# A change to a kernel

A Trainium2 kernel in raw Bass. Each change is traced through the code before it is run; then its result is given, and at the end why.

## The inputs

From the reference program:

~~~python
kernel_name = 'mk_conv_attn_hybrid_d2_conv_nhwc256_r4_6891e7'
~~~

The reference program's inputs, by name, type and shape:

~~~text
x: float32 [32, 16, 16, 64]
L0_conv_w_q: float32 [1, 1, 64, 256]
L0_conv_w_k: float32 [1, 1, 64, 256]
L0_conv_w_v: float32 [1, 1, 64, 256]
L0_conv_w_local: float32 [3, 3, 256, 256]
L0_conv_b_local: float32 [256]
L0_conv_w_out: float32 [1, 1, 256, 64]
L0_conv_b_out: float32 [64]
L1_attn_gamma: float32 [64]
L1_attn_beta: float32 [64]
L1_attn_Wq: float32 [64, 256]
L1_attn_Wk: float32 [64, 256]
L1_attn_Wv: float32 [64, 256]
L1_attn_Wg: float32 [64, 256]
L1_attn_bg: float32 [256]
L1_attn_Wo: float32 [256, 64]
L1_attn_bo: float32 [64]
L1_ffn_router_w: float32 [8, 64]
L1_ffn_w1: float32 [8, 682, 64]
L1_ffn_w2: float32 [8, 64, 682]
L1_ffn_w3: float32 [8, 682, 64]
~~~

## The kernel

This version passes the check below. Parts that the changes do not touch are left out, as marked.

~~~python
from contextlib import ExitStack
import concourse.bass as bass
from concourse import mybir
F32 = mybir.dt.float32
F32R = mybir.dt.float32r
ALU = mybir.AluOpType
ACT = mybir.ActivationFunctionType
AX = mybir.AxisListType
P = 128
BATCH, SIDE, C = 32, 16, 64
L = SIDE * SIDE
TOK = BATCH * L
TILES = TOK // P
HEADS, D = 8, 32
# ... lines 15 to 20 left out
    def __init__(self, engine, sem, per=0):
        self.engine, self.sem, self.per = engine, sem, per
        self.base, self.n = 0, 0
    def round(self, i):
        assert self.per == 0 or self.n in (0, self.per), (self.n, self.per)
        self.base, self.n = i * self.per, 0
# ... lines 27 to 31 left out
    def then(self, ins):
        self.did(ins)
        self.settle()
class Shared:
    pass
def allocate(nc, ctx):
    def sb(name, shape, dt=F32):
        return ctx.enter_context(nc.sbuf_tensor(name, shape, dt))
    s = Shared()
    s.ident = sb("ident", [P, P])
    s.x1 = sb("residual", [P, TILES, C])
# ... lines 43 to 45 left out
def constants(nc, s, sem):
    done, filled = sem("constants_done"), sem("constants_filled")
    with nc.Block() as block:
        @block.gpsimd
        def _(eng):
            eng.memset(s.ident[:, :], 0.0).then_inc(filled, 1)
            eng.wait_ge(filled, 1)
            eng.affine_select(out=s.ident[:, :], in_=s.ident[:, :], compare_op=ALU.not_equal, fill=1.0,
                              base=0, pattern=[[-1, P]], channel_multiplier=1).then_inc(done, 1)
            eng.memset(s.mean_of_group[:, :], 1.0 / (2 * L)).then_inc(done, 1)
            eng.memset(s.fold[:, :], 0.0).then_inc(filled, 1)
            for half in range(2):
                eng.wait_ge(filled, 2 + half)
                eng.affine_select(out=s.fold[:, :], in_=s.fold[:, :], compare_op=ALU.not_equal, fill=1.0,
                                  base=-half * C, pattern=[[-1, C]], channel_multiplier=1).then_inc(filled, 1)
            eng.wait_ge(filled, 4)
            eng.wait_ge(done, 2)
def conv_weights(nc, ctx, s, a, sem):
    def sb(name, shape, dt=F32):
        return ctx.enter_context(nc.sbuf_tensor(name, shape, dt))
# ... lines 66 to 69 left out
    with ExitStack() as own:
        def tmp(name, shape, dt=F32):
            return own.enter_context(nc.sbuf_tensor(name, shape, dt))
# ... lines 73 to 83 left out
        loads, local_in, w_turned, wT_ready = sem("conv_w_loads"), sem("conv_local_loads"), sem("conv_w_turned"), sem("conv_wT_ready")
# ... lines 85 to 88 left out
        with nc.Block() as block:
            @block.sync
            def _(eng):
                for dst, src in ((wq, a["L0_conv_w_q"]), (wk, a["L0_conv_w_k"]), (wv, a["L0_conv_w_v"])):
                    eng.dma_start(dst[:, :], src.rearrange("a b c n -> (a b c) n")).then_inc(loads, 16)
                eng.dma_start(wout[:, :, :], a["L0_conv_w_out"].rearrange("a b (k p) n -> p (a b k) n", p=P)).then_inc(loads, 16)
                for k in range(2):
                    eng.dma_start(b_local[:, k:k + 1], a["L0_conv_b_local"][k * P:(k + 1) * P].rearrange("(p o) -> p o", o=1)).then_inc(loads, 16)
                eng.dma_start(b_out[:, :], a["L0_conv_b_out"].rearrange("(p o) -> p o", o=1)).then_inc(loads, 16)
# ... lines 98 to 106 left out
            def _(eng):
                eng.wait_ge(loads, 16 * n_loads)
# ... lines 109 to 113 left out
                for h in range(HEADS):
                    k, r = divmod(h, 4)
                    rows = slice(D * r, D * r + D)
# ... lines 117 to 157 left out
            def _(eng):
                for t in range(TAPS):
                    eng.wait_ge(taps_done, t + 1)
                    eng.tensor_copy(tapT[:, t], psB[:, t % 2, 0:2 * P].rearrange("p (b e) -> p b e", b=2)).then_inc(tap_free, 1)
                eng.memset(s.conv_bias[:, :], 0.0).then_inc(dve_did, 1)
                eng.wait_ge(weff_done, 2)
                eng.wait_ge(dve_did, 1)
                eng.tensor_tensor(s.conv_bias[0:C, :], psB[0:C, 1, 256:257], b_out[:, :], ALU.add).then_inc(dve_did, 1)
                eng.tensor_copy(tap[:, 0:8, :], psB[:, 0, :].rearrange("p (t c) -> p t c", c=C)).then_inc(weff_copied, 1)
                eng.tensor_copy(tap[:, 8, :], psB[:, 1, 0:C]).then_inc(weff_copied, 1)
                eng.wait_ge(act_did, 2 * HEADS + 1)
                eng.tensor_tensor(s.tap_w[:, :, 1, :], tap[:, :, :], s.tap_w[:, :, 0, :].bitcast(F32), ALU.subtract).then_inc(dve_did, 1)
def group_norm(nc, s, sem):
    with ExitStack() as own:
        def tmp(name, shape, dt=F32):
            return own.enter_context(nc.sbuf_tensor(name, shape, dt))
# ... lines 174 to 181 left out
        per = BATCH // PARTS
# ... lines 183 to 189 left out
        with nc.Block() as block:
            @block.tensor
            def _(eng):
                eng.wait_ge(x_in, 16 * 2 * WIN)
                for k, t in enumerate((x, sq)):
                    for q in range(PARTS):
                        if k == 1:
                            eng.wait_ge(squares, 1)
                        for h in range(2):
                            first = 2 * q * per + h
                            last = eng.matmul(ps[:, k, q, :], s.mean_of_group[:, :], t[:, first:2 * (q + 1) * per:2, :],
                                              start=(h == 0), stop=(h == 1))
                        last.then_inc(sums, 1)
            @block.scalar
            def _(eng):
                eng.wait_ge(centered, 2)
                eng.activation(sq[:, :, :], x[:, :, :], ACT.Square).then_inc(squares, 1)
                eng.wait_ge(var_ready, 1)
                eng.activation(fix[:, :, :], var[:, :, :], ACT.Sqrt).then_inc(roots, 1)
            @block.vector
            def _(eng):
# ... lines 211 to 224 left out
                eng.tensor_scalar(var[:, :, :], var[:, :, :], 1e-5, None, ALU.add).then_inc(var_ready, 1)
# ... lines 226 to 228 left out
                for h in range(2):
                    eng.tensor_tensor(half(s.xn, h), half(x, h), spread(rstd), ALU.mult).then_inc(normed, 1)
# ... lines 231 to 235 left out
def conv_attention(nc, s, a, sem):
    with ExitStack() as own:
        def tmp(name, shape, dt=F32):
            return own.enter_context(nc.sbuf_tensor(name, shape, dt))
# ... lines 240 to 253 left out
        def bank(name):
            return own.enter_context(nc.psum_tensor(name, [P, 512], F32))
# ... lines 256 to 258 left out
        conv_n, evict_n, zero_n = sem("conv_done_n"), sem("evicted_n"), sem("border_zero")
# ... lines 260 to 275 left out
        def rows(half):
            return slice(half * C, (half + 1) * C)
        with nc.Block() as block:
            @block.sync
            def _(eng):
                x = a["x"].rearrange("b (h4 r) c e -> b (h4 r c) e", r=1).rearrange("b (g q) e -> q b g e", q=4)
                for q in range(4):
                    eng.dma_start(s.x1[q * BATCH:(q + 1) * BATCH, :, :], x[q]).then_inc(s.x1_in, 16)
                def stage(n, par):
                    wait(eng, turned_n, n - 1)
                    eng.dma_start(staged[par][:, :, :], s.xn[:, bass.ds(2 * n, 2), :]).then_inc(staged_n[par], 16)
                def body(n, par, pair):
                    if there(n + 2):
                        stage(n + 2, par)
                stage(0, 0)
                stage(1, 1)
                images(eng, body)
            @block.gpsimd
            def _(eng):
                for i in range(W2):
                    eng.memset(xp[i][:, :, :].bitcast(F32), 0.0).then_inc(zero_n, 1)
                eng.memset(one[:, :], 1.0).then_inc(zero_n, 1)
                eng.wait_ge(zero_n, W2 + 1)
# ... lines 299 to 302 left out
                def padded(n, par):
                    eng.wait_ge(xw_n, n + 1)
                    wait(eng, conv_n, n - 1)
                    for t in range(2):
                        eng.tensor_tensor(interior(par, t), squares(par, t),
                                          one[:, 0:1].unsqueeze(2).unsqueeze(3).to_broadcast([P, WIN, 2, WIN]), ALU.mult).then_inc(hi_n, 1)
# ... lines 309 to 312 left out
                def normalize(n, e):
# ... lines 314 to 316 left out
                    eng.tensor_tensor(probs[e][:, :, :], shifted[e][:, :, :],
                                      rden[e][:, :].unsqueeze(2).to_broadcast([P, HEADS, WTOK]), ALU.mult).then_inc(prob_n, 1)
# ... lines 319 to 410 left out
            def _(eng):
                def windows(n, par):
# ... lines 413 to 415 left out
                    eng.activation(xw[par][:, :, :], ps_x[:, 0:L].rearrange("p (w j) -> p w j", w=4), ACT.Copy).then_inc(xw_n, 1)
# ... lines 417 to 431 left out
                def evict(n):
                    eng.wait_ge(o_n, n + 1)
                    eng.activation(s.conv[:, bass.ds(n * L, L)], ps_c[:, 0:L], ACT.Identity, bias=s.conv_bias[:, 0:1]).then_inc(evict_n, 1)
# ... lines 435 to 454 left out
            def _(eng):
# ... lines 456 to 465 left out
                def maximum(n, e):
                    eng.wait_ge(s_n, n + 1)
                    eng.tensor_reduce(mx[e][:, :], scores(e), AX.X, ALU.max).then_inc(max_n, 1)
                def shift(n, e):
                    eng.wait_ge(max_n, 2 * n + e + 1)
                    wait(eng, prob_n, 2 * n + e - 1)
                    eng.tensor_tensor(shifted[e][:, :, :], scores(e),
                                      mx[e][:, :].unsqueeze(2).to_broadcast([P, HEADS, WTOK]), ALU.subtract).then_inc(sub_n, 1)
                def sums(n, e):
                    eng.wait_ge(exp_n, 2 * n + e + 1)
                    eng.tensor_reduce(den[e][:, :], shifted[e][:, :, :], AX.X, ALU.add).then_inc(den_n, 1)
# ... lines 477 to 495 left out
def axial_weights(nc, s, a, sem):
    with ExitStack() as own:
        def tmp(name, shape, dt=F32):
            return own.enter_context(nc.sbuf_tensor(name, shape, dt))
        raw = tmp("proj_raw", [P, 4, HC])
        loads, kept, scaled, split_n = sem("proj_loads"), sem("kept_loads"), sem("proj_scaled"), sem("proj_split")
        with nc.Block() as block:
            @block.sync
            def _(eng):
                for i, n in enumerate(("q", "k", "g", "v")):
                    for half in range(2):
                        eng.dma_start(raw[half * C:(half + 1) * C, i, :], a[f"L1_attn_W{n}"]).then_inc(loads, 16)
                eng.dma_start(s.wo[:, :, :], a["L1_attn_Wo"].rearrange("(k p) n -> p k n", p=P)).then_inc(kept, 16)
                eng.dma_start(s.bo[:, :], a["L1_attn_bo"].partition_broadcast(P)).then_inc(kept, 16)
                for k in range(2):
                    eng.dma_start(s.bg[:, k:k + 1], a["L1_attn_bg"][k * P:(k + 1) * P].rearrange("(p o) -> p o", o=1)).then_inc(kept, 16)
                eng.dma_start(s.gamma[:, :], a["L1_attn_gamma"].partition_broadcast(P)).then_inc(kept, 16)
                eng.dma_start(s.beta[:, :], a["L1_attn_beta"].partition_broadcast(P)).then_inc(kept, 16)
                eng.wait_ge(kept, 16 * 6)
                eng.wait_ge(s.x1_in, 16 * 4)
            @block.scalar
            def _(eng):
                eng.wait_ge(scaled, 1)
                eng.activation(s.proj[0][:, :, :], raw[:, :, :], ACT.Copy).then_inc(split_n, 1)
            @block.vector
            def _(eng):
                eng.wait_ge(loads, 16 * 8)
                eng.tensor_scalar(raw[:, 0, :], raw[:, 0, :], D ** -0.5 * L ** -0.5, None, ALU.mult).then_inc(scaled, 1)
                eng.wait_ge(split_n, 1)
                eng.tensor_tensor(s.proj[1][:, :, :], raw[:, :, :], s.proj[0][:, :, :].bitcast(F32), ALU.subtract).then_inc(split_n, 1)
# ... lines 526 to 530 left out
QUARTERS = 4
QTILES = TILES // QUARTERS
def sym(n):
    return not isinstance(n, int)
def wait(eng, semaphore, n):
    if sym(n) or n > 0:
        eng.wait_ge(semaphore, n)
# ... lines 538 to 543 left out
def ln_center(eng, mine, b, center_n):
    mine.then(eng.tensor_reduce(b.sum[:, :], b.x[:, :, :], AX.X, ALU.add))
    mine.then(eng.tensor_scalar(b.sum[:, :], b.sum[:, :], 1.0 / C, None, ALU.mult))
    eng.tensor_tensor(b.xc[:, :, :], b.x[:, :, :], b.sum[:, :].unsqueeze(2).to_broadcast([P, PAIR, C]), ALU.subtract).then_inc(center_n, 1)
def ln_variance(eng, mine, b, sq_n, sq_wait, var_n):
# ... lines 549 to 551 left out
    eng.tensor_scalar(b.var[:, :], b.var[:, :], (1 + eps) / C, eps * eps, ALU.mult, ALU.add).then_inc(var_n, 1)
# ... lines 553 to 566 left out
def axial_scores(nc, s, sem):
    with ExitStack() as own:
        def tmp(name, shape, dt=F32):
            return own.enter_context(nc.sbuf_tensor(name, shape, dt))
# ... lines 571 to 579 left out
        def bank(name):
            return own.enter_context(nc.psum_tensor(name, [P, 512], F32))
# ... lines 582 to 587 left out
        qk_n, q_c, k_c, moved_n, att_n, zero_n = (sem("ax_qk_n"), sem("ax_q_copied"), sem("ax_k_copied"),
# ... lines 589 to 598 left out
        with nc.Block() as block:
            @block.gpsimd
            def _(eng):
                eng.memset(zero[:, :], 0.0).then_inc(zero_n, 1)
                eng.memset(s.att_w[:, :, :], 0.0).then_inc(zero_n, 1)
                eng.wait_ge(zero_n, 2)
                by_position = s.conv[:, :].rearrange("p (s l) -> p l s", l=L)
                def keep(m):
                    eng.wait_ge(res_n, m + 1)
                    eng.tensor_copy(s.x1[:, bass.ds(m * PAIR, PAIR), :], b.x[:, :, :]).then_inc(kept_n, 1)
                def body(m, par, half, norms, projects):
                    if norms:
                        wait(eng, f_n, m - 1)
                        eng.tensor_copy(staged[par][:, :, :], by_position[:, bass.ds(4 * PAIR * m, 4 * PAIR), :]).then_inc(staged_n, 1)
# ... lines 613 to 617 left out
            def _(eng):
                def body(p, pb):
                    eng.wait_ge(q_c, 4 * p + 4)
                    eng.wait_ge(k_c, 4 * p + 4)
                    for h in range(4):
                        for t in range(GROUP):
                            eng.dma_start(qkl[pb][t * D:(t + 1) * D, :, h, :, :].rearrange("p k s l -> p k (s l)"),
                                          qk[pb][h * D:(h + 1) * D, :, t, :, :].rearrange("p k s l -> p k (s l)")).then_inc(moved_n[pb], 16)
                body(0, 0)
                body(1, 1)
                with eng.Fori(1, PAIRS // 2) as i:
                    for pb in range(2):
                        body(2 * i + pb, pb)
            @block.tensor
            def _(eng):
                eng.wait_ge(zero_n, 2)
# ... lines 634 to 684 left out
            def _(eng):
# ... lines 686 to 691 left out
                def body(m, par, half, norms, projects):
                    if projects:
                        for j in range(2):
                            eng.wait_ge(x_n, 2 * m - 1 + j)
                            eng.activation(s.xt[:, bass.ds((2 * m - 2 + j) * GTOK, GTOK)], ps_x[j][:, :], ACT.Copy).then_inc(xt_n, 1)
# ... lines 697 to 714 left out
            def _(eng):
# ... lines 716 to 721 left out
                def body(m, par, half, norms, projects):
# ... lines 723 to 725 left out
                    if norms:
# ... lines 727 to 729 left out
                        eng.tensor_tensor(b.x[:, :, :], s.x1[:, bass.ds(m * PAIR, PAIR), :],
                                          ps_f[:, :].rearrange("p (t c) -> p t c", t=PAIR), ALU.add).then_inc(res_n, 1)
# ... lines 732 to 742 left out
                    if norms:
                        mine.then(eng.tensor_tensor(b.xc[:, :, :], b.xc[:, :, :], s.gamma[:, :].unsqueeze(1).to_broadcast(wide), ALU.mult))
                        eng.tensor_tensor(b.xc[:, :, :], b.xc[:, :, :], s.beta[:, :].unsqueeze(1).to_broadcast(wide), ALU.add).then_inc(z_n, 1)
# ... lines 746 to 753 left out
                for h in range(4):
                    rows = slice(h * BATCH, (h + 1) * BATCH)
# ... lines 756 to 758 left out
                eng.tensor_tensor(att[:, :, :], att[:, :, :], top[:, :].unsqueeze(2).to_broadcast([P, 2, BATCH]), ALU.subtract).then_inc(top_n, 1)
# ... lines 760 to 764 left out
                for h in range(4):
                    for q in range(4):
                        rows = slice(q * BATCH, (q + 1) * BATCH)
                        mine.did(eng.tensor_copy(s.att_w[rows, h::4, rows], attT[h * BATCH:(h + 1) * BATCH, :, :]))
                mine.settle()
def axial_values(nc, s, sem):
    with ExitStack() as own:
        def tmp(name, shape, dt=F32):
            return own.enter_context(nc.sbuf_tensor(name, shape, dt))
# ... lines 774 to 779 left out
        def bank(name):
            return own.enter_context(nc.psum_tensor(name, [P, 512], F32))
# ... lines 782 to 792 left out
        with nc.Block() as block:
            @block.gpsimd
            def _(eng):
                def body(g, par):
                    wait(eng, g_n, 2 * (g - par))
                    eng.tensor_copy(xs[par][:, :], s.xt[:, bass.ds(g * GTOK, GTOK)].bitcast(F32)).then_inc(xs_n, 1)
                by_groups(eng, body)
# ... lines 800 to 852 left out
            def _(eng):
                def body(g, par, this, before):
                    if not this:
                        return
                    wait(eng, og_n, 2 * (g - par))
                    for m in range(2):
                        eng.wait_ge(g_n, 2 * g + m + 1)
                        eng.activation(gate[par][:, m, :], ps_v[m][:, :], ACT.Sigmoid, bias=s.bg[:, m:m + 1]).then_inc(g_c, 1)
                    wait(eng, t_n, 2 * (g - par))
                    for m in range(2):
                        eng.wait_ge(o_n, 2 * g + m + 1)
                        eng.activation(o[par][:, :, m * P:(m + 1) * P].rearrange("p t (h c) -> p h t c", c=D),
                                       ps_o[m][:, :].rearrange("p (h t c) -> p h t c", h=4, t=GROUP), ACT.Copy).then_inc(o_c, 1)
                rounds(eng, body)
            @block.vector
            def _(eng):
                def body(g, par, this, before):
# ... lines 870 to 875 left out
                    if before:
                        for m in range(2):
                            eng.wait_ge(t_n, 2 * g + m - 1)
                            eng.wait_ge(g_c, 2 * g + m - 1)
                            eng.tensor_tensor(og[1 - par][:, m, :], ps_t[m][:, :], gate[1 - par][:, m, :], ALU.mult).then_inc(og_n, 1)
                        eng.wait_ge(r_n, g)
                        wait(eng, res_n, g - 1)
                        eng.tensor_tensor(biased[:, :, :], ps_r[:, 0:GROUP * C].rearrange("p (t c) -> p t c", c=C),
                                          s.bo[:, :].unsqueeze(1).to_broadcast([P, GROUP, C]), ALU.add).then_inc(biased_n, 1)
                        eng.wait_ge(biased_n, g)
                        tiles = s.x1[:, bass.ds((g - 1) * GROUP, GROUP), :]
                        eng.tensor_tensor(tiles, tiles, biased[:, :, :], ALU.add).then_inc(res_n, 1)
                rounds(eng, body)
EXPERTS, HID = 8, 682
# ... lines 890 to 892 left out
SLOT = 512
FTILES = 2 * TOK // SLOT + EXPERTS - 1
SLOTS = FTILES * SLOT
EXPERT_ROWS = TOK // SLOT
R = SLOT // P
ROW = C + 2
def expert_weights(nc, s, a, sem):
    with ExitStack() as own:
        def tmp(name, shape, dt=F32):
            return own.enter_context(nc.sbuf_tensor(name, shape, dt))
# ... lines 903 to 910 left out
        with nc.Block() as block:
            @block.gpsimd
            def _(eng):
                for i in range(2):
                    eng.memset(w13[i][:, HCHUNKS - 1], 0.0).then_inc(zeroed, 1)
                    eng.memset(w2[i][:, HID:HPAD], 0.0).then_inc(zeroed, 1)
                for t in range(TILES):
                    for k in range(2):
                        eng.indirect_dma_start(s.slot_x[:, :], bass.IndirectOffsetOnAxis(s.slot[k][:, t:t + 1], 0),
                                               s.rows[k][:, t, :], None).then_inc(sent, 16)
                eng.wait_ge(sent, 16 * 2 * TILES)
            @block.sync
            def _(eng):
                eng.wait_ge(zeroed, 4)
                whole = (HCHUNKS - 1) * HCHUNK
                for e in range(EXPERTS):
                    i = e % 2
                    if e >= 2:
                        eng.wait_ge(turned, 3 * (e - 1))
                    for m, name in enumerate(("w1", "w3")):
                        w = a[f"L1_ffn_{name}"][e]
                        eng.dma_start(w13[i][:, 0:HCHUNKS - 1, m, :], w[0:whole, :].rearrange("(k p) c -> p k c", p=HCHUNK)).then_inc(in_n[i], 16)
                        eng.dma_start(w13[i][0:HID - whole, HCHUNKS - 1, m, :], w[whole:HID, :]).then_inc(in_n[i], 16)
                    eng.dma_start(w2[i][:, 0:HID], a["L1_ffn_w2"][e]).then_inc(in_n[i], 16)
# ... lines 935 to 952 left out
            def _(eng):
                for e in range(EXPERTS):
                    i = e % 2
                    eng.wait_ge(turned, 3 * e + 1)
                    eng.activation(s.w13[:, e, 0:HALF * HCHUNK], ps[0][i][:, 0:HALF * HCHUNK], ACT.Copy).then_inc(first_n, 1)
                    eng.wait_ge(turned, 3 * e + 3)
                    eng.activation(s.w2[:, e, :, :], ps_2[i][0:HCHUNK, 0:HCHUNKS * C].rearrange("p (k c) -> p k c", c=C),
                                   ACT.Copy).then_inc(w2_n, 1)
            @block.vector
            def _(eng):
                for e in range(EXPERTS):
                    eng.wait_ge(turned, 3 * e + 2)
                    eng.tensor_copy(s.w13[:, e, HALF * HCHUNK:HPAD], ps[1][e % 2][:, 0:HALF * HCHUNK]).then_inc(second_n, 1)
def route(nc, s, a, sem):
    with ExitStack() as own:
        def tmp(name, shape, dt=F32):
            return own.enter_context(nc.sbuf_tensor(name, shape, dt))
        mean, var, rstd, root = (tmp(f"rt_{n}", [P, TILES]) for n in ("mean", "var", "rstd", "root_of_var"))
        sq = [tmp(f"rt_sq{i}", [P, QTILES, C]) for i in range(2)]
        hl = [tmp(f"rt_hl{i}", [P, QTILES, P]) for i in range(2)]
        xt = [tmp(f"rt_xt{i}", [P, GTOK]) for i in range(2)]
        probs, work = tmp("rt_probs", [P, TILES, EXPERTS]), tmp("rt_work", [P, TILES, EXPERTS])
        pick = [tmp(f"rt_pick{k}", [P, TILES, EXPERTS]) for k in range(2)]
        number = tmp("rt_number", [P, EXPERTS])
        best = [tmp(f"rt_best{k}", [P, TILES]) for k in range(2)]
        small = tmp("rt_small", [P, TILES])
        before, ones = tmp("rt_before", [P, P]), tmp("rt_ones", [P, P])
        total, ahead = tmp("rt_total", [P, EXPERTS, TILES]), tmp("rt_ahead", [P, EXPERTS, TILES])
        one_row = tmp("rt_one_row", [P, TILES])
        step = tmp("rt_step", [P, EXPERT_ROWS])
        over = tmp("rt_over", [P, EXPERTS, EXPERT_ROWS])
        count, end, start = tmp("rt_count", [P, EXPERTS]), tmp("rt_end", [P, EXPERTS]), tmp("rt_start", [P, EXPERTS])
        slot_f = tmp("rt_slot_f", [P, TILES])
        tile_no = tmp("rt_tile_no", [P, FTILES])
        past = tmp("rt_past", [P, FTILES, EXPERTS])
        owner = tmp("rt_owner", [P, FTILES])
        first = tmp("rt_first_of_owner", [P, FTILES])
        adds = tmp("rt_adds_before", [P, 1 + FTILES + 1])
        def bank(name):
            return own.enter_context(nc.psum_tensor(name, [P, 512], F32))
        ps_x, ps_l, ps_p, ps_c = [bank(f"rt_ps_x{i}") for i in range(2)], bank("rt_ps_l"), bank("rt_ps_p"), bank("rt_ps_c")
        center_n, sq_n, var_n, root_n, z_n, hi_n, lo_n, x_n, xt_n, l_n, twin_n = (
            sem(f"rt_{n}") for n in ("center", "sq", "var", "root", "z", "hi", "lo", "x", "xt", "logit", "second_rows"))
        const_n, max_n, exp_n, picked_n, ranked_n, slots_n, zero_n = (
            sem(f"rt_{n}") for n in ("const", "max", "exp", "picked", "ranked", "slots", "zero_slots"))
        rw_n = sem("rt_router_loads")
        filled_n, ids_n = sem("rt_filled"), sem("rt_ids")
        blank = tmp("rt_blank", [P, R, ROW])
        def quarter(q):
            return slice(q * QTILES, (q + 1) * QTILES)
        with nc.Block() as block:
            @block.sync
            def _(eng):
                for half in range(2):
                    eng.dma_start(s.router[half * C:(half + 1) * C, :], a["L1_ffn_router_w"].rearrange("e c -> c e"),
                                  allow_slow_non_contiguous=True).then_inc(rw_n, 16)
# ... lines 1009 to 1031 stand in the diff
                eng.affine_select(out=before[:, :], in_=ones[:, :], compare_op=ALU.is_gt, fill=0.0, base=0,
                                  pattern=[[1, P]], channel_multiplier=-1).then_inc(const_n, 1)
                eng.iota(adds[:, 1:1 + FTILES + 1], pattern=[[16 * R, (FTILES + 1) // 4], [0, 4]], base=0, channel_multiplier=0,
                         allow_small_or_imprecise_dtypes=True).then_inc(ids_n, 1)
                eng.memset(adds[:, 0:1], 0.0).then_inc(ids_n, 1)
# ... lines 1037 to 1043 stand in the diff
                def logits(g):
                    eng.wait_ge(xt_n, g + 1)
                    for t in range(GROUP):
                        tile = g * GROUP + t
                        last = eng.matmul(ps_l[:, tile * EXPERTS:(tile + 1) * EXPERTS], xt[g % 2][:, t * P:(t + 1) * P], s.router[:, :],
                                          start=True, stop=True)
                    last.then_inc(l_n, 1)
                for g in range(GROUPS):
                    q, place = divmod(g, QTILES // GROUP)
                    if place == 0:
# ... lines 1054 to 1064 left out
                chosen = work[:, :, :].rearrange("p t e -> p (t e)")
                eng.matmul(ps_p[:, :], before[:, :], chosen, start=True, stop=True)
                eng.matmul(ps_c[:, :], ones[:, :], chosen, start=True, stop=True).then_inc(ranked_n, 1)
            @block.scalar
            def _(eng):
                def square(q):
                    wait(eng, var_n, q - 1)
                    eng.wait_ge(center_n, q + 1)
                    eng.activation(sq[q % 2][:, :, :], s.rows[0][:, quarter(q), 0:C], ACT.Square).then_inc(sq_n, 1)
# ... lines 1074 to 1080 left out
                for q in range(QUARTERS):
# ... lines 1082 to 1091 left out
                    eng.activation(hl[q % 2][:, :, 0:C].bitcast(F32R), s.rows[0][:, quarter(q), 0:C], ACT.Copy).then_inc(hi_n, 1)
                    eng.activation(s.rows[1][:, quarter(q), 0:C], s.rows[0][:, quarter(q), 0:C], ACT.Copy).then_inc(twin_n, 1)
# ... lines 1094 to 1098 left out
                eng.wait_ge(twin_n, QUARTERS)
# ... lines 1100 to 1102 left out
            def _(eng):
# ... lines 1104 to 1106 left out
                def center(q):
# ... lines 1108 to 1110 left out
                    eng.tensor_tensor(s.rows[0][:, quarter(q), 0:C], x, over_channels(mean, q), ALU.subtract).then_inc(center_n, 1)
                center(0)
                center(1)
                for q in range(QUARTERS):
# ... lines 1115 to 1117 left out
                    eng.tensor_scalar(v, v, 1.0 / C, 1e-5, ALU.mult, ALU.add).then_inc(var_n, 1)
# ... lines 1119 to 1123 left out
                    eng.tensor_tensor(s.rows[0][:, quarter(q), 0:C], s.rows[0][:, quarter(q), 0:C], over_channels(rstd, q),
                                      ALU.mult).then_inc(z_n, 1)
# ... lines 1126 to 1153 left out
                eng.tensor_tensor(work[:, :, :], pick[0][:, :, :], pick[1][:, :, :], ALU.add).then_inc(picked_n, 1)
# ... lines 1155 to 1167 left out
                mine.then(eng.tensor_tensor_scan(end[:, :], one_row[:, 0:EXPERTS], count[:, :], 0.0, ALU.mult, ALU.add))
                mine.then(eng.tensor_tensor(start[:, :], end[:, :], count[:, :], ALU.subtract))
                mine.then(eng.tensor_scalar(start[:, :], start[:, :], float(SLOT), None, ALU.mult))
                mine.then(eng.tensor_tensor(ahead[:, :, :], ahead[:, :, :], total[:, :, :], ALU.subtract))
                mine.then(eng.tensor_tensor(ahead[:, :, :], ahead[:, :, :], start[:, :].unsqueeze(2).to_broadcast([P, EXPERTS, TILES]), ALU.add))
                mine.then(eng.tensor_tensor(probs[:, :, :], ps_p[:, :].rearrange("p (t e) -> p t e", e=EXPERTS),
                                            ahead[:, :, :].rearrange("p e t -> p t e"), ALU.add))
                for k in range(2):
                    mine.then(eng.tensor_tensor(work[:, :, :], probs[:, :, :], pick[k][:, :, :], ALU.mult))
                    mine.then(eng.tensor_reduce(slot_f[:, :], work[:, :, :], AX.X, ALU.add))
                    eng.tensor_copy(s.slot[k][:, :], slot_f[:, :]).then_inc(slots_n, 1)
                    eng.wait_ge(slots_n, k + 1)
                mine.then(eng.tensor_tensor(past[:, :, :], tile_no[:, :].unsqueeze(2).to_broadcast([P, FTILES, EXPERTS]),
                                            end[:, :].unsqueeze(1).to_broadcast([P, FTILES, EXPERTS]), ALU.is_ge))
                mine.then(eng.tensor_reduce(owner[:, :], past[:, :, :], AX.X, ALU.add))
                mine.then(eng.tensor_scalar(owner[:, :], owner[:, :], float(EXPERTS - 1), None, ALU.min))
                mine.then(eng.tensor_copy(s.owner[:, :], owner[:, :]))
                mine.then(eng.tensor_tensor(past[:, :, :], past[:, :, :], count[:, :].unsqueeze(1).to_broadcast([P, FTILES, EXPERTS]), ALU.mult))
                mine.then(eng.tensor_reduce(first[:, :], past[:, :, :], AX.X, ALU.add))
                mine.then(eng.tensor_tensor(first[:, :], first[:, :], tile_no[:, :], ALU.is_equal))
# ... lines 1188 to 1194 stand in the diff
def experts(nc, s, sem):
    with ExitStack() as own:
        def tmp(name, shape, dt=F32):
            return own.enter_context(nc.sbuf_tensor(name, shape, dt))
        I32, U32 = mybir.dt.int32, mybir.dt.uint32
        x = [tmp(f"ex_x{i}", [P, R, C + ROW]) for i in range(4)]
        gate = [tmp(f"ex_gate{i}", [P, R]) for i in range(4)]
        number = [tmp(f"ex_number{i}", [P, R], I32) for i in range(4)]
        xt = [tmp(f"ex_xt{i}", [P, SLOT]) for i in range(2)]
        w13 = [tmp(f"ex_w13_{i}", [P, HPAD]) for i in range(2)]
        w2 = [tmp(f"ex_w2_{i}", [HCHUNK, HCHUNKS, C]) for i in range(2)]
        act = [tmp(f"ex_act{i}", [HCHUNK, SLOT]) for i in range(2)]
        h = [tmp(f"ex_h{i}", [HCHUNK, HCHUNKS, SLOT]) for i in range(2)]
        y = tmp("ex_y", [P, SLOT])
        paced = tmp("ex_paced_by", [P, 2])
        out = [tmp(f"ex_out{i}", [P, R, C]) for i in range(2)]
        def bank(name):
            return own.enter_context(nc.psum_tensor(name, [P, 512], F32))
# ... lines 1213 to 1217 left out
        added, paced_n = [sem(f"ex_added{i}") for i in range(4)], sem("ex_paced")
# ... lines 1219 to 1221 left out
        def run(eng, body, rounds=ROUNDS):
# ... lines 1223 to 1233 left out
        def adds(n):
            return 16 * R * n
        def half(i):
            return slice(i * C, (i + 1) * C)
        with nc.Block() as block:
            @block.sync
            def _(eng):
                def load(k, buf):
                    rows = slot_x[bass.ds(k, 1)].rearrange("o p r c -> (o p) r c")
                    eng.dma_start(x[buf][:, :, C:C + ROW], rows).then_inc(x_in[buf], 16)
                    eng.dma_start(x[buf][:, :, 0:C], rows[:, :, 0:C]).then_inc(x_in[buf], 16)
                def body(k, buf, quarter):
                    if sym(k) or k + 4 <= LAST:
                        eng.wait_ge(gate_n, k + 1)
                        eng.wait_ge(x_n, k + 1)
                        load(k + 4, buf)
                for k in range(4):
                    load(k, k)
                run(eng, body, ROUNDS - 1)
            @block.gpsimd
            def _(eng):
                eng.memset(paced[:, :], 1.0).then_inc(paced_n, 1)
                eng.wait_ge(paced_n, 1)
                def wait_result(k, buf):
                    if sym(k) or k > 0:
                        before = eng.value_load(s.adds_before[0:1, bass.ds(k, 1)], min_val=adds(1), max_val=adds(FTILES))
                        eng.wait_ge(added[(buf - 1) % 4], before)
                    eng.wait_ge(paced_n, k + 1)
                    eng.wait_ge(oc_n, k + 1)
# ... lines 1263 to 1270 stand in the diff
                        scatter(k - 2, (buf - 2) % 4)
                run(eng, body)
                for k in (LAST - 1, LAST):
                    wait_result(k, k % 4)
                    scatter(k, k % 4)
                for i in range(4):
                    eng.wait_ge(added[i], adds(len(range(i, FTILES, 4))))
            @block.tensor
            def _(eng):
                def turn_in(k, buf, quarter):
                    eng.wait_ge(x_in[buf], 32 * (quarter + 1))
                    wait(eng, xt_n, k)
                    for r in range(R):
                        last = eng.transpose(ps_x[:, r * P:(r + 1) * P], x[buf][:, r, 0:2 * C], s.ident[:, :])
# ... lines 1285 to 1356 left out
            def _(eng):
                def weights(k, par):
                    e = eng.value_load(s.owner[0:1, bass.ds(k, 1)], min_val=0, max_val=EXPERTS - 1)
                    eng.tensor_scalar(w13[par][:, :], s.w13[:, bass.ds(e, 1), :].rearrange("p o n -> p (o n)"),
                                      1.0, None, ALU.mult).then_inc(w13_n, 1)
                def keep(k, buf, quarter):
                    if after(k, 4):
                        eng.wait_ge(added[buf], adds(quarter))
                    eng.wait_ge(x_in[buf], 32 * (quarter + 1))
                    eng.tensor_copy(gate[buf][:, :], x[buf][:, :, 2 * C])
                    eng.tensor_copy(number[buf][:, :], x[buf][:, :, 2 * C + 1].bitcast(I32)).then_inc(gate_n, 1)
                def result(k, buf, adds_done):
                    eng.wait_ge(o_n, k + 1)
                    if after(k, 2):
                        eng.wait_ge(added[(buf - 2) % 4], adds_done)
                    eng.tensor_tensor(out[buf % 2][:, :, :], ps_o[:, 0:R * C].rearrange("p (r c) -> p r c", c=C),
                                      gate[buf][:, :].unsqueeze(2).to_broadcast([P, R, C]), ALU.mult).then_inc(oc_n, 1)
                def body(k, buf, quarter):
                    par = buf % 2
                    for c in range(HCHUNKS):
# ... lines 1377 to 1379 left out
                            wait(eng, y_n, k - 1)
                        eng.tensor_tensor(h[par][:, c, :], act[c % 2][:, :], ps_3[c % 2][0:HCHUNK, :], ALU.mult).then_inc(h_n, 1)
                        if c == 1 and before_last(k):
                            weights(k + 1, 1 - par)
                        if c == HCHUNKS - 1:
                            keep(k, buf, quarter)
                        if c == 3 and after(k, 2):
                            result(k - 2, (buf - 2) % 4, adds(quarter))
                weights(0, 0)
                run(eng, body)
# ... lines 1390 to 1401 stand in the diff
            return ctx.enter_context(nc.semaphore(name))
        s = allocate(nc, ctx)
        constants(nc, s, sem)
        with ExitStack() as upto_layer2:
            def sb(name, shape, dt=F32):
                return upto_layer2.enter_context(nc.sbuf_tensor(name, shape, dt))
            s.conv = sb("conv_out", [P, TOK])
            with ExitStack() as layer1:
                s.xn = layer1.enter_context(nc.sbuf_tensor("gn_xn", [P, TILES, C], F32))
                s.gn_x, s.gn_x_in = layer1.enter_context(nc.sbuf_tensor("gn_x", [P, TILES, C], F32)), sem("gn_x_in")
# ... lines 1412 to 1414 left out
                conv_attention(nc, s, a, sem)
            s.xt = sb("norm_T", [P, TOK], F32R)
            s.proj = [sb(f"proj{k}", [P, 4, HC], F32R) for k in range(2)]
            s.wo, s.bo, s.bg = sb("wo_sb", [P, 2, C]), sb("bo_sb", [P, C]), sb("bg_sb", [P, 2])
            s.gamma, s.beta = sb("gamma_sb", [P, C]), sb("beta_sb", [P, C])
            s.att_w = sb("att_w", [P, HEADS, P])
            axial_weights(nc, s, a, sem)
            axial_scores(nc, s, sem)
            axial_values(nc, s, sem)
        def sb(name, shape, dt=F32):
            return ctx.enter_context(nc.sbuf_tensor(name, shape, dt))
        s.slot = [sb(f"slot{k}", [P, TILES], mybir.dt.uint32) for k in range(2)]
        s.owner = sb("owner", [P, FTILES], mybir.dt.int32)
        s.adds_before = sb("adds_before", [P, FTILES], mybir.dt.int32)
        s.router = sb("router", [P, EXPERTS])
# ... lines 1430 to 1436 stand in the diff
            expert_weights(nc, s, a, sem)
        experts(nc, s, sem)
        finish(nc, s, out, sem)
_INS = ['x', 'L0_conv_w_q', 'L0_conv_w_k', 'L0_conv_w_v', 'L0_conv_w_local', 'L0_conv_b_local', 'L0_conv_w_out',
        'L0_conv_b_out', 'L1_attn_gamma', 'L1_attn_beta', 'L1_attn_Wq', 'L1_attn_Wk', 'L1_attn_Wv', 'L1_attn_Wg',
        'L1_attn_bg', 'L1_attn_Wo', 'L1_attn_bo', 'L1_ffn_router_w', 'L1_ffn_w1', 'L1_ffn_w2', 'L1_ffn_w3']
_OUTS = [((BATCH, SIDE, SIDE, C), 'float32')]
def kernel(**inputs):
    import numpy as _np
# ... lines 1446 to 1459 left out
~~~

## The check

Each version is built for the chip and then run in the instruction-level simulator with its race detector on. The run must end, and the outputs must be finite and agree with the reference within bounds. A version can fail by a data race, a semaphore race, a deadlock, NaN or inf, wrong values, a read of memory that it has not written, or a refusal by the build. The simulator fills memory that was never written with NaN and refuses most reads of bytes that still belong to an earlier tile. The race detector takes semaphore waits and drains, with what follows from them, as order. Queue order serves between TensorE's matmuls and transposes, except in the row-tile case below; on another engine it does not order a compute instruction's write after an earlier compute instruction's read, whatever the distance. It also counts as data races, when nothing orders them, two engines on one PSUM bank and 32-partition quadrant, reads included; two matmuls from different row tiles of one tiling mode into one bank and quadrant; and two Pool instructions in which different Q7 cores both read or both write the same 16 partitions, the cores being counted from each operand's start partition. A wait on an engine's compute instruction covers its earlier compute instructions. Most reads of SBUF or PSUM bytes last written under another tensor's name are refused, padding included.

## Change 1, to the kernel above

~~~diff
--- before.py
+++ after.py
@@ -1009,23 +1009,15 @@
                 eng.wait_ge(filled_n, 2)
                 eng.dma_start(s.slot_x[:, :].rearrange("(k p r) c -> p k (r c)", p=P, r=R),
                               blank[:, :, :].rearrange("p r c -> p (r c)").unsqueeze(1).to_broadcast([P, FTILES, R * ROW])).then_inc(zero_n, 16)
-                rows = s.summed[0:TOK, :].rearrange("(b g q) e -> q b g e", b=BATCH, q=4)
-                for q in range(4):
-                    eng.dma_start(rows[q], s.x1[q * BATCH:(q + 1) * BATCH, :, :]).then_inc(zero_n, 16)
-                eng.dma_start(s.summed[TOK:TOK + SLOT, :].rearrange("(p r) c -> p r c", p=P), blank[:, :, 0:C]).then_inc(zero_n, 16)
-                eng.wait_ge(zero_n, 16 * 6)
+                eng.wait_ge(zero_n, 16)
             @block.gpsimd
             def _(eng):
                 eng.memset(blank[:, :, :], 0.0).then_inc(filled_n, 1)
+                for k in range(2):
+                    eng.iota(s.rows[k][:, :, C + 1].bitcast(mybir.dt.int32), pattern=[[1, TILES]], base=k * TOK,
+                             channel_multiplier=TILES).then_inc(ids_n, 1)
                 eng.wait_ge(filled_n, 1)
-                for q in range(4):
-                    wait(eng, ids_n, q)
-                    eng.iota(s.rows[0][q * BATCH:(q + 1) * BATCH, :, C + 1].bitcast(mybir.dt.int32), pattern=[[4, TILES]], base=q,
-                             channel_multiplier=L).then_inc(ids_n, 1)
-                eng.wait_ge(ids_n, 4)
-                eng.tensor_copy(s.rows[1][:, :, C + 1].bitcast(mybir.dt.int32), s.rows[0][:, :, C + 1].bitcast(mybir.dt.int32)).then_inc(ids_n, 1)
-                eng.wait_ge(filled_n, 1)
-                eng.iota(blank[:, :, C + 1].bitcast(mybir.dt.int32), pattern=[[1, R]], base=TOK, channel_multiplier=R).then_inc(filled_n, 1)
+                eng.iota(blank[:, :, C + 1].bitcast(mybir.dt.int32), pattern=[[1, R]], base=2 * TOK, channel_multiplier=R).then_inc(filled_n, 1)
                 eng.memset(ones[:, :], 1.0).then_inc(const_n, 1)
                 eng.memset(one_row[:, :], 1.0).then_inc(const_n, 1)
                 eng.wait_ge(const_n, 2)
@@ -1037,7 +1029,7 @@
                 for t, n, by in ((number, EXPERTS, 1), (step, EXPERT_ROWS, SLOT), (tile_no, FTILES, 1)):
                     eng.iota(t[:, :], pattern=[[by, n]], base=0, channel_multiplier=0,
                              allow_small_or_imprecise_dtypes=True).then_inc(const_n, 1)
-                eng.wait_ge(ids_n, 7)
+                eng.wait_ge(ids_n, 4)
             @block.tensor
             def _(eng):
                 eng.wait_ge(rw_n, 32)
@@ -1188,7 +1180,7 @@
                 mine.then(eng.tensor_tensor(owner[:, :], tile_no[:, :], end[:, EXPERTS - 1:EXPERTS].to_broadcast([P, FTILES]), ALU.is_ge))
                 mine.then(eng.tensor_tensor(first[:, :], first[:, :], owner[:, :], ALU.max))
                 mine.then(eng.tensor_scalar(first[:, :], first[:, :], 16.0 * R, None, ALU.mult))
-                eng.wait_ge(ids_n, 7)
+                eng.wait_ge(ids_n, 4)
                 mine.then(eng.tensor_tensor(first[:, :], first[:, :], adds[:, 0:FTILES], ALU.add))
                 mine.then(eng.tensor_scalar(first[:, :], first[:, :], 16.0 * R, None, ALU.max))
                 mine.then(eng.tensor_copy(s.adds_before[:, :], first[:, :]))
@@ -1263,8 +1255,8 @@
                     eng.tensor_tensor(paced[:, 1:2], paced[:, 0:1], paced[:, 0:1], ALU.mult).then_inc(paced_n, 1)
                 def scatter(k, buf):
                     for j in range(R):
-                        eng.indirect_dma_start(s.summed[:, :], bass.IndirectOffsetOnAxis(number[buf][:, j:j + 1].bitcast(U32), 0),
-                                               out[buf % 2][:, j, :], None, compute_op=ALU.add).then_inc(added[buf], 16)
+                        eng.indirect_dma_start(s.chosen[:, :], bass.IndirectOffsetOnAxis(number[buf][:, j:j + 1].bitcast(U32), 0),
+                                               out[buf % 2][:, j, :], None).then_inc(added[buf], 16)
                 def body(k, buf, quarter):
                     if after(k, 2):
                         wait_result(k - 2, (buf - 2) % 4)
@@ -1390,12 +1382,34 @@
                 for k in (LAST - 1, LAST):
                     result(k, k % 4, adds((k - 2) // 4 + 1))
 def finish(nc, s, out, sem):
-    copied = sem("output_copied")
-    with nc.Block() as block:
-        @block.sync
-        def _(eng):
-            eng.dma_start(out.rearrange("b r c e -> (b r c) e"), s.summed[0:TOK, :]).then_inc(copied, 16)
-            eng.wait_ge(copied, 16)
+    with ExitStack() as own:
+        first, second = (own.enter_context(nc.sbuf_tensor(f"fin_{n}", [P, TILES, C], F32)) for n in ("first", "second"))
+        loads = [sem(f"fin_loads{q}") for q in range(QUARTERS)]
+        half_n, sum_n, stored = sem("fin_first_added"), sem("fin_both_added"), sem("fin_stored")
+        def part(q):
+            return slice(q * QTILES, (q + 1) * QTILES)
+        with nc.Block() as block:
+            @block.sync
+            def _(eng):
+                for q in range(QUARTERS):
+                    for k, t in enumerate((first, second)):
+                        eng.dma_start(t[:, part(q), :], s.chosen[k * TOK:(k + 1) * TOK, :].rearrange("(p t) c -> p t c", p=P)[:, part(q), :]
+                                      ).then_inc(loads[q], 16)
+            @block.vector
+            def _(eng):
+                for q in range(QUARTERS):
+                    eng.wait_ge(loads[q], 32)
+                    eng.tensor_tensor(first[:, part(q), :], first[:, part(q), :], second[:, part(q), :], ALU.add).then_inc(half_n, 1)
+                    eng.wait_ge(half_n, q + 1)
+                    eng.tensor_tensor(s.x1[:, part(q), :], s.x1[:, part(q), :], first[:, part(q), :], ALU.add).then_inc(sum_n, 1)
+            @block.scalar
+            def _(eng):
+                rows = out.rearrange("b r c e -> b (r c) e").rearrange("b (g j) e -> j b g e", j=4)
+                for q in range(QUARTERS):
+                    eng.wait_ge(sum_n, q + 1)
+                    for j in range(4):
+                        eng.dma_start(rows[j][:, part(q), :], s.x1[j * BATCH:(j + 1) * BATCH, part(q), :]).then_inc(stored, 16)
+                eng.wait_ge(stored, 16 * QUARTERS * 4)
 def hybrid_block(nc, a, out):
     with ExitStack() as ctx:
         def sem(name):
@@ -1430,7 +1444,7 @@
         s.w13 = sb("w13", [P, EXPERTS, HPAD])
         s.w2 = sb("w2_sb", [HCHUNK, EXPERTS, HCHUNKS, C])
         s.slot_x = nc.dram_tensor("slot_x", [SLOTS, ROW], F32, kind="Internal").ap()
-        s.summed = nc.dram_tensor("summed", [TOK + SLOT, C], F32, kind="Internal").ap()
+        s.chosen = nc.dram_tensor("chosen_out", [2 * TOK + SLOT, C], F32, kind="Internal").ap()
         with ExitStack() as dispatch:
             s.rows = [dispatch.enter_context(nc.sbuf_tensor(f"rows{k}", [P, TILES, ROW], F32)) for k in range(2)]
             route(nc, s, a, sem)
~~~

### Trace

1. The hunks, in order.
- Route, sync and gpsimd: the five DMAs that seeded `s.summed` go, and the `zero_n` target drops from 96 to 16. Two whole-height iotas replace the four quadrant iotas and the `tensor_copy` on column `C + 1` of `s.rows`. The base of the `blank` ids becomes `2 * TOK`.
- Route, end of gpsimd: the `ids_n` target goes from 7 to 4.
- Route, vector: the `ids_n` target goes from 7 to 4.
- Experts, `scatter`: destination `s.chosen`, and no `compute_op`.
- `finish`: two new SBUF tensors, seven semaphores, loads, adds and stores.
- `hybrid_block`: `chosen_out` with `2 * TOK + SLOT` rows replaces `summed`.

2. Semaphore counts in route. `ids_n` is raised by the iota for k=0, the iota for k=1, the iota on `adds[:, 1:...]` and `eng.memset(adds[:, 0:1], 0.0)`. That is 4, so both targets equal the full count. Before, it was 4+1+2=7. For `filled_n`, the memset gives 1 and the blank iota, behind `eng.wait_ge(filled_n, 1)`, gives 2; sync waits for 2. For `zero_n`, one DMA of 16 remains and sync waits for 16, so `blank` is not released early. Printed lines show no other waiter on these; some route lines are left out and are not guessed at.

3. Do the new iotas collide with anything? Each writes `s.rows[k][:, :, C + 1]` from partition 0 over 128 partitions, so every Q7 core stays on its own 16 partitions. The GPSIMD page of the Trainium skill assigns core k to partitions 16k onward, and these operands keep that map. The two destinations are different tensors. The printed vector and scalar lines that write `s.rows` write columns `0:C`, which are disjoint bytes. The next reader is the indirect DMA in `expert_weights`, in a later block, and gpsimd ends route with `wait_ge(ids_n, 4)`. No gap there.

4. Values of the ids. TOK=8192 and TILES=64, so id = k·8192 + 64p + t. First is 0 (k=0,p=0,t=0); a middle one is k=1,p=64,t=10: 8192+4096+10=12298; last is 8192+8128+63=16383. Blank ids are 16384 + 4p + r, from 16384 to 16895. `chosen_out` has 16384+512=16896 rows, so every index is in bounds. The output is int32, so no rounding arises there. The ids pass through `s.slot_x` by plain F32 DMA and `number` takes them by `.bitcast(I32)` into an I32 tile. Does the VectorE copy keep them exact? All are below 2^24, so yes, even if they went through fp32.

5. Does the dropped accumulation lose anything? A row id holds k, so the two picks of one token go to different rows. Each real (p,t,k) is sent once, by the loop `for t in range(TILES): for k in range(2)`. Within one scatter the 128 ids of column j are distinct: real ids are unique and blank ones differ by 4p. So the repeated-index trap of the DMA page does not arise inside one DMA.

6. Do scatters of different tiles write the same padding row unordered? Padding rows repeat across experts: tile k slot (p,j) blank always aims at 16384+4p+j. Now these are plain writes, so two unordered ones would be a race. `wait_result` reads `adds_before[k]`. `adds[0]`=0 and `adds[k]`=64·((k-1)//4). If tile k is first of its owner, or past the end, 64 is added.
- k=1, not first: max(0,64)=64 on `added[0]`, so tile 0 is complete.
- k=6, first: 64+64=128 on `added[1]`, which tiles 1 and 5 feed, so tile 5 is complete.
- k=6, not first: 64, tile 1 only; tile 5 belongs to the same expert and is full, hence has no padding.
- k=38, past the end: 64·9+64=640 on `added[1]`, fed by tiles 1,5,...,37, ten tiles, so tile 37 is complete.

Padding stands only in an expert's last tile and in the tail tiles. The tile after either is marked first or past the end, by `ALU.is_equal` and the `max` with `is_ge`. Tile k-2 is also complete, because `result(k)` waits on `added[(buf - 2) % 4]` before `oc_n` and `wait_result` waits for `oc_n`. Chains of padding writes are therefore ordered by semaphores.

7. Is every row of `s.chosen[0:2*TOK]` written before `finish` loads it? Rows are written per slot, and all 39 tiles are scattered: `scatter(k - 2, ...)` in the loop, then LAST-1 and LAST. The experts block closes with `eng.wait_ge(added[i], adds(len(range(i, FTILES, 4))))`, that is 10, 10, 10, 9 tiles. The counts match four 16-increments per tile, so the data has landed. The loss of the zero seed leaves nothing unwritten that is read: rows 16384 and up are never loaded.

8. Loads in `finish`. `"(p t) c -> p t c"` with p=128 puts row 64p+t of half k at `[p, t]`, the same formula as the iota. For q=0, t runs 0..15; q=2, 32..47; q=3, 48..63. Each `loads[q]` receives exactly two DMAs, 32 in all, and vector waits for 32. The DMA page warns that an intermediate value of a semaphore shared by DMAs in flight does not tell which bytes have landed; here the wait is for the full sum.

9. Adds. `first += second` raises `half_n` to q+1, vector waits for q+1, then `s.x1 += first`. The read after write on `first` is thus covered by a semaphore. Later trips touch other slices. Both inputs start at partition 0 in SBUF, so the quadrant rule for two-input VectorE instructions is met. `s.x1` still holds the residual: axial_values wrote it under that name, and no printed expert line writes it.

10. Stores. `x1[j*32+b, g]` holds position 4g+j of image b, by the initial load `"b (g q) e -> q b g e"`. The store uses `"b (g j) e -> j b g e"`, the same map. Token b=3, g=20, j=2 leaves from partition 67, tile 20, to position 82. The scalar queue waits for `sum_n` q+1 before its four stores. Sixteen stores make 256, the target `16 * QUARTERS * 4`. Vector's next write is another quarter, so no store reads a changing slice.

11. Space and operands. `fin_first` and `fin_second` take 16 KiB per partition each, 32 KiB, after the tensors of `experts` are released; `ex_h` alone was 24 KiB. The persistent tensors printed are near 52 KiB. Both new tensors are written by DMA under their own names before any read. Six more semaphores are taken; the total cannot be formed from the printed lines. The indirect call with `None` and no operation has the same form as the dispatch in `expert_weights`.

12. Weighing. The riskiest new access is the plain scatter of repeated padding rows across tiles. It is closed by `eng.wait_ge(added[(buf - 1) % 4], before)` with the first-of-owner increment. Counts, index maps and lifetimes all agree. What remains is the semaphore total and the hidden lines. The forecast is a pass.

Verdict before the run: it passes the check (chance of passing: 91 in 100).

### Result

The version passed the check. It also gave the right result on a Trainium2 chip.

## Why change 1 passed

A near version failed with a data race:

~~~text
RaceCondition: Single-core race (core 0)
WRITE(chosen_out) without proper synchronization with prior op WRITE(chosen_out) that updates ex_added3 to 528, but this WRITE only waited on ex_added3 >= 512. Both are SDMA packets (numbered per (queue, engine) ring, over the whole run, in the order their producers registered them): prior is packet #268 on SWDGE queue 0 (qPoolDynamic) engine 0; current is packet #272 on SWDGE queue 0 (qPoolDynamic) engine 0: same ring (engine 0), but no packet from #268 up to (not including) #272 carries DMB or WB, and a bit on the later packet itself orders nothing before it. Remedy: DMB or WB on the earlier [cut]
[cut]
~~~

From that version to this one:

~~~diff
--- before.py
+++ after.py
@@ -987,4 +987,6 @@
         past = tmp("rt_past", [P, FTILES, EXPERTS])
         owner = tmp("rt_owner", [P, FTILES])
+        first = tmp("rt_first_of_owner", [P, FTILES])
+        adds = tmp("rt_adds_before", [P, 1 + FTILES + 1])
         def bank(name):
             return own.enter_context(nc.psum_tensor(name, [P, 512], F32))
@@ -1022,8 +1024,11 @@
                 eng.affine_select(out=before[:, :], in_=ones[:, :], compare_op=ALU.is_gt, fill=0.0, base=0,
                                   pattern=[[1, P]], channel_multiplier=-1).then_inc(const_n, 1)
+                eng.iota(adds[:, 1:1 + FTILES + 1], pattern=[[16 * R, (FTILES + 1) // 4], [0, 4]], base=0, channel_multiplier=0,
+                         allow_small_or_imprecise_dtypes=True).then_inc(ids_n, 1)
+                eng.memset(adds[:, 0:1], 0.0).then_inc(ids_n, 1)
                 for t, n, by in ((number, EXPERTS, 1), (step, EXPERT_ROWS, SLOT), (tile_no, FTILES, 1)):
                     eng.iota(t[:, :], pattern=[[by, n]], base=0, channel_multiplier=0,
                              allow_small_or_imprecise_dtypes=True).then_inc(const_n, 1)
-                eng.wait_ge(ids_n, 2)
+                eng.wait_ge(ids_n, 4)
             @block.tensor
             def _(eng):
@@ -1170,4 +1175,14 @@
                 mine.then(eng.tensor_scalar(owner[:, :], owner[:, :], float(EXPERTS - 1), None, ALU.min))
                 mine.then(eng.tensor_copy(s.owner[:, :], owner[:, :]))
+                mine.then(eng.tensor_tensor(past[:, :, :], past[:, :, :], count[:, :].unsqueeze(1).to_broadcast([P, FTILES, EXPERTS]), ALU.mult))
+                mine.then(eng.tensor_reduce(first[:, :], past[:, :, :], AX.X, ALU.add))
+                mine.then(eng.tensor_tensor(first[:, :], first[:, :], tile_no[:, :], ALU.is_equal))
+                mine.then(eng.tensor_tensor(owner[:, :], tile_no[:, :], end[:, EXPERTS - 1:EXPERTS].to_broadcast([P, FTILES]), ALU.is_ge))
+                mine.then(eng.tensor_tensor(first[:, :], first[:, :], owner[:, :], ALU.max))
+                mine.then(eng.tensor_scalar(first[:, :], first[:, :], 16.0 * R, None, ALU.mult))
+                eng.wait_ge(ids_n, 4)
+                mine.then(eng.tensor_tensor(first[:, :], first[:, :], adds[:, 0:FTILES], ALU.add))
+                mine.then(eng.tensor_scalar(first[:, :], first[:, :], 16.0 * R, None, ALU.max))
+                mine.then(eng.tensor_copy(s.adds_before[:, :], first[:, :]))
 def experts(nc, s, sem):
     with ExitStack() as own:
@@ -1233,4 +1248,7 @@
                 eng.wait_ge(paced_n, 1)
                 def wait_result(k, buf):
+                    if sym(k) or k > 0:
+                        before = eng.value_load(s.adds_before[0:1, bass.ds(k, 1)], min_val=adds(1), max_val=adds(FTILES))
+                        eng.wait_ge(added[(buf - 1) % 4], before)
                     eng.wait_ge(paced_n, k + 1)
                     eng.wait_ge(oc_n, k + 1)
@@ -1422,4 +1440,5 @@
         s.slot = [sb(f"slot{k}", [P, TILES], mybir.dt.uint32) for k in range(2)]
         s.owner = sb("owner", [P, FTILES], mybir.dt.int32)
+        s.adds_before = sb("adds_before", [P, FTILES], mybir.dt.int32)
         s.router = sb("router", [P, EXPERTS])
         s.w13 = sb("w13", [P, EXPERTS, HPAD])
~~~

The easiest place to break is the plain scatter into `s.chosen`. Padding rows have ids `2 * TOK` plus 4p + r in every tile, so two tiles that both hold padding write the same DRAM rows. The order a kernel author has between two DMAs is the first one's completion semaphore: that is the DMA page's rule. The message applies it within one ring, where it finds no packet that carries a barrier bit (DMB or WB) either.

`eng.wait_ge(added[(buf - 1) % 4], before)` supplies the order. It waits for the whole preceding tile when tile k is first of its owner or past the end, the only tiles that directly follow padding.

The near version lacks that wait, `s.adds_before` and the arithmetic behind it. Its message fits. `ex_added3` reaches 512 after eight tiles (3 to 31), so 528 is the first scatter of tile 35. The later write, four packets on, is likely tile 36, behind a wait that reaches only through tile 31.

Here `adds[36]` is 64·8 = 512, and the 64 added for a first or past-the-end tile makes 576, which is all nine tiles through 35.

`finish` never loads the padding rows, so the near race would probably not change the output on a chip (not run).

The trace in hindsight. The forecast was right, and step 6 decided it. It asked whether padding rows of different tiles are written unordered and closed that with the `before` wait. Its values recount: 64 for tile 1, 128 for tile 6 as a first tile, 640 for tile 38.



Step 11 rests partly on left-out lines: "near 52 KiB" and "24 KiB" need `HPAD` and `HCHUNKS`, which are not printed, and it admits that the semaphore total cannot be formed. The pass settles both doubts: the build found the space and the semaphores. The right result on the chip supports the id and residual maps of steps 4, 8 and 10.

To carry over. When an accumulating scatter becomes a plain one with shared padding rows, find which tiles repeat a destination row, and check by count that the later tile's scatter waits for the full completion sum of the earlier tile.
